# Edge-softmax front end of the GAT layer: destination-score scan and most of the running-maximum work moved between the source-score picks, with more columns fetched by indirect gather

A Trainium2 kernel in raw Bass, reviewed for correctness before it was run.

## The reference

~~~python
import numpy as np
import jax
import jax.numpy as jnp
def _softmax(x, axis=-1):
    return jax.nn.softmax(x, axis=axis)
def _gelu(x):
    return jax.nn.gelu(x, approximate=True)
def _silu(x):
    return jax.nn.silu(x)
def _sigmoid(x):
    return jax.nn.sigmoid(x)
def _layernorm(x, axis=-1, eps=1e-05):
    m = jnp.mean(x, axis=axis, keepdims=True)
    v = jnp.var(x, axis=axis, keepdims=True)
    return (x - m) / jnp.sqrt(v + eps)
def _scatter_add(tgt, idx, src, axis=0):
    return tgt.at[idx].add(src)
def _segment_sum(src, seg, n):
    return jax.ops.segment_sum(src, seg, n)
kernel_name = 'mk_gnn_preln_d2_gnn_r8_27dfb2'
def setup_inputs(seed: int=0):
    np.random.seed(seed)
    _w = jnp.asarray
    def _rec_inputs():
        import jax
        import jax.numpy as jnp
        _gk = jax.random.key(seed)
        x = -0.0002117 + 1 * jax.random.normal(jax.random.fold_in(_gk, 1), (6250, 512), jnp.float32)
        src = jax.random.randint(jax.random.fold_in(_gk, 2), (100000,), 0, 6250, jnp.int32)
        dst = jnp.minimum((6250 * jax.random.uniform(jax.random.fold_in(_gk, 3), (100000,)) ** 2.0).astype(jnp.int32), 49999)
        _o = jnp.argsort(dst, stable=True)
        src = src[_o]
        dst = dst[_o]
        return (x, src, dst)
    x, src, dst = _rec_inputs()
    def _L0_gnn_setup():
        import jax, jax.numpy as jnp
        import numpy as np
        N = 6250
        E = 50000
        IN_FEATS = 512
        HEADS = 8
        OUT_FEATS = 64
        NEG_SLOPE = 0.2
        key = jax.random.key(seed)
        ks = jax.random.split(key, 12)
        HF = HEADS * OUT_FEATS
        s = 1.0 / np.sqrt(IN_FEATS)
        inp = {'feat': jax.random.normal(ks[0], (N, IN_FEATS), dtype=jnp.float32), 'src': jax.random.randint(ks[1], (E,), 0, N, dtype=jnp.int32), 'dst': jax.random.randint(ks[2], (E,), 0, N, dtype=jnp.int32), 'W_src': jax.random.normal(ks[3], (IN_FEATS, HF), dtype=jnp.float32) * s, 'b_src': jax.random.normal(ks[4], (HF,), dtype=jnp.float32) * 0.01, 'W_dst': jax.random.normal(ks[5], (IN_FEATS, HF), dtype=jnp.float32) * s, 'b_dst': jax.random.normal(ks[6], (HF,), dtype=jnp.float32) * 0.01, 'W_val': jax.random.normal(ks[7], (IN_FEATS, HF), dtype=jnp.float32) * s, 'b_val': jax.random.normal(ks[8], (HF,), dtype=jnp.float32) * 0.01, 'attn_l': jax.random.normal(ks[9], (HEADS, OUT_FEATS), dtype=jnp.float32) * 0.1, 'attn_r': jax.random.normal(ks[10], (HEADS, OUT_FEATS), dtype=jnp.float32) * 0.1}
        return inp
    _L0_gnn_all = _L0_gnn_setup()
    _L0_gnn_in = {k: v for k, v in _L0_gnn_all.items() if k in ('W_src', 'b_src', 'W_dst', 'b_dst', 'W_val', 'b_val', 'attn_l', 'attn_r')}
    del _L0_gnn_all
    def _L1_gnn_setup():
        import jax, jax.numpy as jnp
        import numpy as np
        N_NODES = 6250
        N_EDGES = 50000
        D = 512
        SELF_LOOP_W = 2.0
        def _gcn_layer(x, W, b, src, dst, n_nodes):
            h = x @ W
            ones = jnp.ones(src.shape[0], dtype=h.dtype)
            deg = jax.ops.segment_sum(ones, dst, num_segments=n_nodes) + SELF_LOOP_W
            dinv = jnp.where(deg > 0, jax.lax.rsqrt(deg), 0.0)
            norm = dinv[src] * dinv[dst]
            msgs = h[src] * norm[:, None]
            agg = jax.ops.segment_sum(msgs, dst, num_segments=n_nodes)
            agg = agg + h * (SELF_LOOP_W * dinv * dinv)[:, None]
            return agg + b
        key = jax.random.key(seed)
        k0, k1, k2, k3 = jax.random.split(key, 4)
        t_rep = jax.random.normal(k0, (N_NODES, D), dtype=jnp.float32)
        edge_index = jax.random.randint(k1, (2, N_EDGES), 0, N_NODES, dtype=jnp.int64)
        W1 = jax.random.normal(k2, (D, D), dtype=jnp.float32) / np.sqrt(D).astype(np.float32)
        b1 = jnp.zeros((D,), jnp.float32)
        W2 = jax.random.normal(k3, (D, D), dtype=jnp.float32) / np.sqrt(D).astype(np.float32)
        b2 = jnp.zeros((D,), jnp.float32)
        return {'t_rep': t_rep, 'edge_index': edge_index, 'W1': W1, 'b1': b1, 'W2': W2, 'b2': b2}
    _L1_gnn_all = _L1_gnn_setup()
    _L1_gnn_in = {k: v for k, v in _L1_gnn_all.items() if k in ('W1', 'b1', 'W2', 'b2')}
    del _L1_gnn_all
    return {'x': x, 'src': src, 'dst': dst, 'L0_gnn_W_src': _L0_gnn_in['W_src'], 'L0_gnn_b_src': _L0_gnn_in['b_src'], 'L0_gnn_W_dst': _L0_gnn_in['W_dst'], 'L0_gnn_b_dst': _L0_gnn_in['b_dst'], 'L0_gnn_W_val': _L0_gnn_in['W_val'], 'L0_gnn_b_val': _L0_gnn_in['b_val'], 'L0_gnn_attn_l': _L0_gnn_in['attn_l'], 'L0_gnn_attn_r': _L0_gnn_in['attn_r'], 'L1_gnn_W1': _L1_gnn_in['W1'], 'L1_gnn_b1': _L1_gnn_in['b1'], 'L1_gnn_W2': _L1_gnn_in['W2'], 'L1_gnn_b2': _L1_gnn_in['b2']}
def reference(x, src, dst, L0_gnn_W_src, L0_gnn_b_src, L0_gnn_W_dst, L0_gnn_b_dst, L0_gnn_W_val, L0_gnn_b_val, L0_gnn_attn_l, L0_gnn_attn_r, L1_gnn_W1, L1_gnn_b1, L1_gnn_W2, L1_gnn_b2):
    import jax
    import jax.numpy as jnp
    def _L0_gnn_ref(feat, src, dst, W_src, b_src, W_dst, b_dst, W_val, b_val, attn_l, attn_r):
        import jax, jax.numpy as jnp
        import numpy as np
        N = 6250
        E = 50000
        IN_FEATS = 512
        HEADS = 8
        OUT_FEATS = 64
        NEG_SLOPE = 0.2
        feat_src = (feat @ W_src + b_src).reshape(N, HEADS, OUT_FEATS)
        feat_dst = (feat @ W_dst + b_dst).reshape(N, HEADS, OUT_FEATS)
        feat_v = (feat @ W_val + b_val).reshape(N, HEADS, OUT_FEATS)
        el = jnp.einsum('nhf,hf->nh', feat_src, attn_l)
        er = jnp.einsum('nhf,hf->nh', feat_dst, attn_r)
        e = el[src] + er[dst]
        e = jnp.where(e >= 0, e, NEG_SLOPE * e)
        e_max = jax.ops.segment_max(e, dst, num_segments=N)
        e_max = jnp.where(jnp.isfinite(e_max), e_max, 0.0)
        exp_e = jnp.exp(e - e_max[dst])
        denom = jax.ops.segment_sum(exp_e, dst, num_segments=N)
        a = exp_e / jnp.maximum(denom[dst], 1e-16)
        msg = feat_v[src] * a[:, :, None]
        rst = jax.ops.segment_sum(msg, dst, num_segments=N)
        return rst.reshape(N, HEADS * OUT_FEATS)
    def _L1_gnn_ref(t_rep, edge_index, W1, b1, W2, b2):
        import jax, jax.numpy as jnp
        import numpy as np
        N_NODES = 6250
        N_EDGES = 50000
        D = 512
        SELF_LOOP_W = 2.0
        def _gcn_layer(x, W, b, src, dst, n_nodes):
            h = x @ W
            ones = jnp.ones(src.shape[0], dtype=h.dtype)
            deg = jax.ops.segment_sum(ones, dst, num_segments=n_nodes) + SELF_LOOP_W
            dinv = jnp.where(deg > 0, jax.lax.rsqrt(deg), 0.0)
            norm = dinv[src] * dinv[dst]
            msgs = h[src] * norm[:, None]
            agg = jax.ops.segment_sum(msgs, dst, num_segments=n_nodes)
            agg = agg + h * (SELF_LOOP_W * dinv * dinv)[:, None]
            return agg + b
        src, dst = (edge_index[0], edge_index[1])
        x = _gcn_layer(t_rep, W1, b1, src, dst, N_NODES)
        x = jax.nn.relu(x)
        x = _gcn_layer(x, W2, b2, src, dst, N_NODES)
        x = jax.nn.relu(x)
        return x
    edge_index = jnp.stack([src, dst])
    h = jnp.maximum(_layernorm(x, axis=-1), 0.0)
    x = x + _L0_gnn_ref(h, src, dst, L0_gnn_W_src, L0_gnn_b_src, L0_gnn_W_dst, L0_gnn_b_dst, L0_gnn_W_val, L0_gnn_b_val, L0_gnn_attn_l, L0_gnn_attn_r)
    h = jnp.maximum(_layernorm(x, axis=-1), 0.0)
    x = x + _L1_gnn_ref(h, edge_index, L1_gnn_W1, L1_gnn_b1, L1_gnn_W2, L1_gnn_b2)
    return x
_drawn_inputs = setup_inputs
def setup_inputs(seed=0):
    import zlib
    import numpy as np
    out = dict(_drawn_inputs(seed))
    spreads = {'L1_gnn_b1': (0.0, 0.1), 'L1_gnn_b2': (0.0, 0.1)}
    factors = {'L0_gnn_b_src': 8.0,
     'L0_gnn_W_dst': 2.978,
     'L0_gnn_b_dst': 8.0,
     'L0_gnn_b_val': 6.481,
     'L0_gnn_attn_r': 2.827}
    for name, (base, spread) in spreads.items():
        noise = np.random.default_rng([zlib.crc32(name.encode()), seed]).standard_normal(out[name].shape)
        drawn = base * np.exp(spread * noise) if base else spread * noise
        out[name] = jnp.asarray(drawn.astype(out[name].dtype))
    for name, factor in factors.items():
        out[name] = (out[name] * factor).astype(out[name].dtype)
    return out
~~~

## The kernel before

This version passed the check below.

Parts that the change does not touch are left out, as marked.

~~~python
import numpy as np
import concourse.bass as bass
from concourse import mybir
from contextlib import ExitStack
F32 = mybir.dt.float32
BF16 = mybir.dt.bfloat16
F16 = mybir.dt.float16
I32 = mybir.dt.int32
ALU = mybir.AluOpType
ACT = mybir.ActivationFunctionType
AX = mybir.AxisListType
ds = bass.ds
P = 128
N, E, D, H = 6250, 100000, 512, 8
F = D // H
KC = D // P
TILES = -(-N // P)
NP = TILES * P
LAST = N - (TILES - 1) * P
J = -(-E // P)
EP = J * P
SLOTS = 8
BANKS = 4
SUMS = 8
HOTS = 8
AW = D
# ... lines 27 to 35 left out
CUT = Cut(2)
CHUNK_BLOCKS = -(-J // P)
UNITS = J // 2
RING = (6, 12)
SIXTH = -(-2 ** 16 // 6)
TWELFTH = -(-2 ** 16 // 12)
GE = CUT.edges
GROUPS = CUT.groups
SP = CUT.steps
XL = 8
OS = 8
EARLY_X1 = 12
GROUP = 4
ENDS = 16
LAG = 2
OFFS = 8
WORD = 1023
MSGS = 5
BEHIND = 4
GAT_SUMS = 6
WB = 12
ROW = 391
ROWS = EP // ROW
SEEK = 7
GROUPED = (0, 8, 24, TILES)
XACT = 3
AHEAD = 8
GCOLS = 18
PCOLS = J - GCOLS
PB = -(-PCOLS // P)
Q = 4
ZW = 184
KT = 4
NA = -(-TILES // KT)
EARLY = GCOLS
V1 = 14
V_AT = (V1 + 11, V1 + 19, V1 + 29)
EXP_AT = (V1 + 25, V1 + 25)
W_AT = (V1 + 32, V1 + 32, V1 + 33, V1 + 33, V1 + 34, V1 + 34, TILES, TILES)
HT = 4
ER_LOAD = 104
W_EXTRA = 2 * GE * H
XR = 4
SHORT = 3
SETTLED = UNITS
BIG = 1e38
EPS = 1e-5
SLOPE = 0.2
class Step:
    def __init__(self, k, j, count, inner, turn=None):
        self.k, self.j, self.count, self.inner, self.turn = k, j, count, inner, turn
    def live(self, lag=0):
        return self.inner or 0 <= self.k - lag < self.count
    def past(self, n, lag=0):
        return self.inner or self.k - lag >= n
def pipelined(eng, count, unroll, lag, body, tail=0):
    lo = -(-(lag + unroll) // unroll) * unroll
    hi = lo + (count - tail - lo) // unroll * unroll
    for k in range(lo):
        body(Step(k, k % unroll, count, False, k // unroll))
    if hi > lo:
        with eng.Fori(0, (hi - lo) // unroll) as i:
            for j in range(unroll):
                body(Step(i * unroll + (lo + j), j, count, True, i + lo // unroll))
    for k in range(max(lo, hi), count + lag):
        body(Step(k, k % unroll, count, False, k // unroll))
def build(nc, x, src, dst, W_src, b_src, W_dst, b_dst, W_val, b_val, attn_l, attn_r, W1, b1, W2, b2, out):
    ctx = ExitStack()
    with ctx:
        def sb(name, shape, dt=F32):
            return ctx.enter_context(nc.sbuf_tensor(name, shape, dt))
        def ps(name, shape):
            return ctx.enter_context(nc.psum_tensor(name, shape, F32))
        def sem(name):
            return ctx.enter_context(nc.semaphore(name))
        def dram(name, shape, dt=F32):
            return nc.dram_tensor(name, shape, dt, kind="Internal").ap()
# ... lines 113 to 128 left out
        big = sb("big", [P, TILES * (D + H)])
        edge = sb("edge", [P, 2 * J * H])
        rows_wmat = sb("rows_wmat", [P, SLOTS * AW + KC * (D + 2 * H)])
        rows_w = rows_wmat[:, 0:SLOTS * AW].rearrange("p (s n) -> p s n", n=AW)
# ... lines 133 to 163 left out
        drel = sb("drel", [P, 2 * SP])
        slot_i = sb("slot_i", [1, 8 + CUT.blocks * P], I32)
        hist = sb("hist", [P, TILES])
        dinv = sb("dinv", [P, TILES])
        ind = sb("ind", [P, TILES])
        small = sb("small", [P, 8, TILES])
        er_idx = sb("er_idx", [P, TILES], I32)
        den_idx = sb("den_idx", [P, TILES], I32)
        zeros = sb("zeros", [P, ZW])[:, :]
        need_row = src_flat[0:1, 0:SP // 2]
        slot_row = [src_flat[0:1, SP // 2 + n * SP:SP // 2 + (n + 1) * SP] for n in range(2)]
        edgecols_i = sb("edgecols_i", [P, 2], I32)
        edgecols = sb("edgecols", [P, 2])
        stepcols = sb("stepcols", [P, 6, CUT.blocks])
        tail_st = sb("tail_st", [P, 2, H])
        carry = sb("carry", [P, H])
        hots = sb("hots", [P, HOTS * 2 * P])
        el = edge[:, 0:J * H].rearrange("p (j h) -> p j h", h=H)
        top = edge[:, J * H:2 * J * H].rearrange("p (j h) -> p j h", h=H)
        w_step = edge[:, 0:SP * 2 * H].rearrange("p (w q) -> p w q", q=2 * H)
        w_rows = edge[:, SP * 2 * H:SP * 2 * H + 2 * GE * H].rearrange("p (b n) -> p b n", b=2)
        w_row_of = [w_rows[:, b, :] if b < 2 else None for b in range(CUT.blocks)]
        msgs = edge[:, SP * 2 * H:SP * 2 * H + MSGS * 2 * AW].rearrange("p (m c n) -> p m c n", m=MSGS, n=AW)
        gcn_ring = edge[:, 0:2 * RING[1] * D].rearrange("p (s n) -> p s n", n=D)
        xr_ring = edge[:, 0:XR * D].rearrange("p (s n) -> p s n", n=D)
        rden = big[:, TILES * D:TILES * (D + H)].rearrange("p (t h) -> p t h", h=H)
        eler = eler_hots[:, :].rearrange("p (t q) -> p t q", q=2 * H)
        onehot = hots[:, :].rearrange("p (b c n) -> p b c n", b=HOTS, c=2)
        group_hots = hots[:, :].rearrange("p (g e n) -> p g e n", g=HOTS // GROUP, n=P)
        dist = eler_hots[:, 0:4 * P].rearrange("p (b c n) -> p b c n", b=2, c=2)
        stat = big[:, TILES * D:TILES * (D + 6)].rearrange("p (t s) -> p t s", s=6)
        ln = small[:, 0:4, :]
        iota_i = small[:, 4:7, :].rearrange("p s t -> p (s t)")[:, 0:P].bitcast(I32)
        W_src_sb = wmat[:, :, 0:D]
        rows = rows_w[:, :, 0:D]
        setup = edge[:, J * H + J:J * H + J + (KC + 4) * D].rearrange("p (s n) -> p s n", n=D)
        W_dst_sb = setup[:, 0:KC, :]
        attn_sb = setup[:, KC:KC + 2, :]
        bsd_sb = setup[:, KC + 2:KC + 4, :]
        seek_ring = edge[:, J * H + J:J * H + J + 2 * SEEK * ROW].bitcast(I32).rearrange("p (s n) -> p s n", n=ROW)
        lasts_i = ends_row[:, 0:ROWS - 1]
        lasts = slot_i[0:1, 0:ROWS - 1].bitcast(F32)
# ... lines 206 to 209 left out
        def x1_buffer(t):
            t = t % EARLY_X1
            return rows[:, t, :] if t < 8 else wmat[:, t - 8, 0:D]
        class Region:
            def __init__(self, ap):
                self.ap, self.at = ap, 0
            def __call__(self, n):
                self.at += n
                assert self.at <= self.ap.shape[1]
                return self.ap[:, self.at - n:self.at]
        part = Region(edge[:, :])
        fold = part(2 * KC * D).rearrange("p (s k n) -> p s k n", s=2, k=KC)
        bfold = part(2 * D).rearrange("p (s n) -> p s n", s=2)
        g_i = [src_group[0:1, 0:GROUPS], src_group[0:1, GROUPS:2 * GROUPS]]
        part = Region(edge[:, 0:PCOLS * H])
        g_row = part(2 * CUT.blocks * P)[0:1, :].rearrange("p (s g) -> p s g", s=2)
        below = part(SEEK * (ROW // 2 + 1)).bitcast(BF16).rearrange("p (s n) -> p s n", s=SEEK)
        g_first = stepcols[:, 2, :]
        g_val = stepcols[:, 3, :].bitcast(BF16).rearrange("p (g v) -> p g v", v=2)
        part = Region(edge[:, J * H:2 * J * H])
        dst_i = part(J).bitcast(I32)
        blk_i = part(J).bitcast(I32)
        blk_f = part(J)
        low_i = part(J).bitcast(I32)
        low_f = part(J)
        src_hot = part(KT * Q * P).bitcast(BF16).rearrange("p (b k n) -> p b k n", b=2, k=KT)
        part = Region(rows_w[:, 2:6, :].rearrange("p s n -> p (s n)"))
        low_all = part(4 * Q * P // 2).bitcast(F16).rearrange("p (b n) -> p b n", b=4)
        picked = part(2 * Q * NA * H).rearrange("p (b q h a) -> p b q h a", b=2, q=Q, h=H)
        a_hot = part(2 * Q * NA).rearrange("p (b q a) -> p b q a", b=2, q=Q)
        part = Region(big[:, :])
        er = part(J * H).rearrange("p (j h) -> p j h", h=H)
        dst_f = part(J)
        cont = part(J + 1)
        pen = part(J + 1)
        carry_row = part(3 * (P + 1))[0:H, :].rearrange("p (s n) -> p s n", s=3)
        pen_head, pen_tail = part(J), part(J)
        scanned = part.at
        ht_ring = part(HT * D).rearrange("p (s n) -> p s n", s=HT)
        ringed = part.at
        halves = [slice(half * (J // 2), (half + 1) * (J // 2)) for half in range(2)]
        for b in range(2):
            w_row_of[2 + b] = big[:, ringed + b * GE * H:ringed + (b + 1) * GE * H]
        dst_i_of = part(CUT.blocks * GE).bitcast(I32).rearrange("p (b e) -> p b e", e=GE)
        src_i_of = part(CHUNK_BLOCKS * P).bitcast(I32)
        b_f = part(2 * D).rearrange("p (b n) -> p b n", b=2)
        src_far = part(Q * P).bitcast(F16).rearrange("p (b n) -> p b n", b=2)
        el_parts = part(3 * NA * KT * H // 2).bitcast(BF16).rearrange("p (s k h a) -> p s k h a", s=3, k=KT, h=H)
        el_rest = part(TILES * H).rearrange("p (t h) -> p t h", h=H)
        low_T = part(PB * P // 2).bitcast(F16).rearrange("p (b n) -> p b n", n=P)
        step_of = part(CUT.blocks * P).bitcast(I32)
        g_from = part(CUT.blocks ** 2 * P // 2).bitcast(BF16).rearrange("p (g n) -> p g n", n=CUT.blocks * P)
        def low_blocks():
            whole, rest = divmod(PCOLS, P)
            blocks = [((misc, hist_ps)[lo // BANKS], lo, min(BANKS, whole - lo), P) for lo in range(0, whole, BANKS)]
            return blocks + [(sum_ps[0], whole, 1, rest)] * (rest > 0)
        def ht_out(slot):
            return rows[:, (4, 5, 0, 1)[slot], :]
# ... lines 268 to 290 left out
        far_dist, far_set = sem("far_dist"), sem("far_set")
        er_kept, er_first_in, w_placed_odd = map(sem, ("er_kept", "er_first_in", "w_placed_odd"))
        el_kept, er_zeroed, v_sum, v_set, step_of_set = map(sem, (
            "el_kept", "er_zeroed", "v_sum", "v_set", "step_of_set"))
        wval_in, fold_loads = fold_in, 6
        v_kept = [sem("v_kept0"), sem("v_kept1")]
        el_in = [sem("el_in0"), sem("el_in1")]
        stepdst_in = sem("stepdst_in")
        er_in, w_kept = map(sem, ("er_in", "w_kept"))
        er_scattered = [sem("er_scattered0"), sem("er_scattered1")]
        w_in = [sem(f"w_in{k}") for k in range(CUT.blocks)]
# ... lines 302 to 304 left out
        w_turned, w_placed, big_zeroed = map(sem, ("w_turned", "w_placed", "big_zeroed"))
        low_kept, src_hot_set, el_summed, a_hot_set, el_masked, el_picked = map(sem, (
            "low_kept", "src_hot_set", "el_summed", "a_hot_set", "el_masked", "el_picked"))
        low_in = [sem(f"low_in{b}") for b in range(4)]
        ht_kept, low_before = low_in, [16 * len(range(n, TILES, HT)) for n in range(HT)]
        gcn_rows_in = [sem(f"gcn_rows_in{u}") for u in range(RING[1] // 2)]
        gat_rows_in = [sem(f"gat_rows_in{u}") for u in range(RING[0])]
        agg = []
        for n, (name, c) in enumerate((("gat", 0), ("gcn1", 1), ("gcn2", 1))):
            units = RING[c]
            agg.append(dict(
                units=units, told=1 + c,
                rows_in=(gat_rows_in, gcn_rows_in)[c],
                rows_before=[32 * (n == 2) * sum(1 for g in range(UNITS) if g % units // 2 == u) for u in range(units // 2)]
                if c else [0] * units,
                rows_ready=sem(f"{name}_rows_ready"),
                dist_set=sem(f"{name}_dist_set"), onehot_set=sem(f"{name}_onehot_set"),
# ... lines 322 to 340 left out
        def slot_total(t, par, per=16):
            return (t - par) * (per // 2) + per
        def all_landed(eng, pair, count):
            for b in range(2):
                n = sum(1 for k in range(count) if k // AHEAD % 2 == b)
# ... lines 346 to 363 left out
        def _(dve):
            def did(ins):
                prep[0] += 1
                ins.then_inc(dve_prep, 1)
                dve.wait_ge(dve_prep, prep[0])
            def issue(ins):
                prep[0] += 1
                ins.then_inc(dve_prep, 1)
            def settle():
                dve.wait_ge(dve_prep, prep[0])
            def turned():
                pe_steps[0] += 1
# ... lines 376 to 501 left out
            did(dve.scalar_tensor_tensor(small[:, 1, :], row_of, float(ROW), in_row, ALU.mult, ALU.add))
            marks["pos"] = prep[0]
            dve.wait_ge(edges_in, 16)
            did(dve.tensor_scalar(low_i[:, 0:PCOLS], src_flat[:, 0:PCOLS], KT * P - 1, None, ALU.bitwise_and))
            did(dve.tensor_copy(low_f[:, 0:PCOLS], low_i[:, 0:PCOLS]))
            marks["low"] = prep[0]
            dve.wait_ge(dst_in, 16)
            did(dve.tensor_copy(dst_f, dst_i))
            dve.wait_ge(borders_in, 32)
            did(dve.tensor_copy(edgecols[:, :], edgecols_i[:, :]))
            did(dve.tensor_tensor(cont[:, 1:J], dst_f[:, 1:J], dst_f[:, 0:J - 1], ALU.is_equal))
            did(dve.tensor_tensor(cont[:, 0:1], dst_f[:, 0:1], edgecols[:, 0:1], ALU.is_equal))
            did(dve.tensor_tensor(cont[:, J:J + 1], dst_f[:, J - 1:J], edgecols[:, 1:2], ALU.is_equal))
            did(dve.tensor_scalar(pen, cont, -1.0, BIG, ALU.add, ALU.mult))
            issue(dve.tensor_tensor_scan(pen_head, pen[:, 0:J], pen[:, 0:J], 0.0, ALU.min, ALU.min))
            did(dve.tensor_tensor_scan(pen_tail[:, ::-1], pen[:, 1:J + 1][:, ::-1], pen[:, 1:J + 1][:, ::-1], 0.0,
                                       ALU.min, ALU.min))
            turned()
            did(dve.tensor_copy(small[:, 2, :], misc[:, 0:TILES]))
            did(dve.tensor_tensor(small[:, 2, 0:TILES - 1], small[:, 2, 0:TILES - 1], misc[:, P:P + TILES - 1], ALU.add))
            did(dve.tensor_tensor(hist[:, :], small[:, 2, :], small[:, 1, :], ALU.subtract))
            did(dve.tensor_scalar(hist[:, :], hist[:, :], 0.0, None, ALU.max))
            marks["hist"] = prep[0]
            did(dve.tensor_copy(small[:, 0, :], node_i[:, :]))
            did(dve.tensor_tensor(small[:, 3, :], small[:, 1, :], small[:, 0, :], ALU.subtract))
# ... lines 527 to 530 left out
            did(dve.scalar_tensor_tensor(small[:, 5, :], small[:, 1, :], -1.0, hist[:, :], ALU.add, ALU.add))
            did(dve.tensor_scalar(den_idx[:, :], small[:, 5, :], 0.0, None, ALU.max))
            marks["den_idx"] = prep[0]
            did(dve.tensor_scalar(deg, hist[:, :], 2.0, None, ALU.add))
            did(dve.tensor_scalar(eps_deg, hist[:, :], 2.0, EPS, ALU.add, ALU.mult))
            did(dve.tensor_scalar(blk_i[:, 0:PCOLS], src_flat[:, 0:PCOLS], 9, None, ALU.arith_shift_right))
            did(dve.tensor_copy(blk_f[:, 0:PCOLS], blk_i[:, 0:PCOLS]))
            turned()
            for bank, lo, n, rows_in in low_blocks():
                issue(dve.tensor_copy(low_T[0:rows_in, lo:lo + n, :], bank[0:rows_in, 0:n * P].rearrange("p (b n) -> p b n", n=P)))
            settle()
            marks["low_T"] = prep[0]
            dve.wait_ge(step_of_set, 1)
            blocks = CUT.blocks
# ... lines 545 to 548 left out
            for g in range(blocks):
                issue(dve.tensor_scalar(g_from[:, g, :], step_of, g_first[:, g:g + 1], None, ALU.is_ge))
            settle()
            marks["from"] = prep[0]
            turned()
            cols = stepcols[:, :, :]
            did(dve.tensor_copy(cols[:, 0:2, :], tr[1][:, 0:2 * blocks].rearrange("p (b v) -> p v b", v=2)))
            did(dve.tensor_scalar(gidx[:, :], cols[:, 0, :], -1.0, None, ALU.add))
            marks["gidx"] = prep[0]
            did(dve.tensor_scalar(need_i[:, :], cols[:, 0, :], 1.0, float(UNITS), ALU.max, ALU.min))
            did(dve.tensor_scalar(slotcol_i[0][:, :], gidx[:, :], float(SIXTH), None, ALU.mult))
            did(dve.tensor_scalar(slotcol_i[0][:, :], slotcol_i[0][:, :], 16, None, ALU.arith_shift_right))
            did(dve.tensor_copy(cols[:, 4, :], slotcol_i[0][:, :]))
            did(dve.scalar_tensor_tensor(cols[:, 5, :], cols[:, 4, :], -float(RING[0]), cols[:, 0, :], ALU.mult, ALU.add))
            did(dve.tensor_scalar(slotcol_i[0][:, :], cols[:, 5, :], -1.0, float(2 * AW), ALU.add, ALU.mult))
            did(dve.tensor_scalar(slotcol_i[1][:, :], gidx[:, :], float(TWELFTH), None, ALU.mult))
            did(dve.tensor_scalar(slotcol_i[1][:, :], slotcol_i[1][:, :], 16, None, ALU.arith_shift_right))
            did(dve.tensor_copy(cols[:, 4, :], slotcol_i[1][:, :]))
            did(dve.scalar_tensor_tensor(cols[:, 5, :], cols[:, 4, :], -float(RING[1]), cols[:, 0, :], ALU.mult, ALU.add))
            did(dve.tensor_scalar(slotcol_i[1][:, :], cols[:, 5, :], -1.0, float(2 * D), ALU.add, ALU.mult))
            did(dve.tensor_tensor(cols[:, 4, :], cols[:, 1, :], stepf[:, 0:blocks], ALU.add))
            did(dve.tensor_scalar(tile0[:, :], cols[:, 4, :], float(P), None, ALU.mult))
            did(dve.tensor_scalar(cols[:, 5, :], cols[:, 4, :], float(TILES - 1), float(AW), ALU.min, ALU.mult))
            marks["slots"] = prep[0]
            turned()
            did(dve.memset(slot_i[0:1, 0:LAG], 0))
            did(dve.tensor_copy(slot_i[0:1, LAG:LAG + blocks * P], mm[0][0:1, 0:blocks * P]))
            marks["slots_out"] = prep[0]
            def pick(s):
                if s.live(2):
                    g, par = s.k - 2, s.j % 2
                    dve.tensor_tensor(a_hot[:, par, :, :], blk_f[:, ds(g * Q, Q)].unsqueeze(2).to_broadcast([P, Q, NA]),
                                      iota[:, 0:NA].unsqueeze(1).to_broadcast([P, Q, NA]), ALU.is_equal).then_inc(a_hot_set, 1)
                if s.live():
                    g, par = s.k, s.j % 2
                    dve.wait_ge(low_in[s.j], (g - s.j) * 4 + (16 + low_before[s.j]))
                    if s.past(2):
                        dve.wait_ge(el_summed, g - 1)
                    for kt in range(KT - 1):
                        dve.tensor_scalar(src_hot[:, par, kt, :], low_all[:, s.j, :], low_id[:, kt:kt + 1], None,
                                          ALU.is_equal).then_inc(src_hot_set, 1)
                if s.live(2):
                    g, par = s.k - 2, s.j % 2
                    dve.wait_ge(a_hot_set, g + 1)
                    dve.wait_ge(el_summed, g + 1)
                    dve.tensor_tensor(picked[:, par, :, :, :],
                                      sum_ps[(s.j - 2) % 4][:, 0:Q * NA * H].rearrange("p (q h a) -> p q h a", q=Q, h=H),
                                      a_hot[:, par, :, :].unsqueeze(2).to_broadcast([P, Q, H, NA]),
                                      ALU.mult).then_inc(el_masked, 1)
                if s.live(3):
                    g, par = s.k - 3, (s.j - 3) % 2
                    dve.wait_ge(el_masked, g + 1)
                    dve.tensor_reduce(edge[:, ds(g * (Q * H), Q * H)].rearrange("p (q h) -> p q h", h=H),
                                      picked[:, par, :, :, :], AX.X, ALU.add).then_inc(el_picked, 1)
            pipelined(dve, PCOLS // Q, 4, 3, pick)
            dve.wait_ge(el_picked, PCOLS // Q)
            def carries(local, back):
                through = pen_tail[:, 0:1] if back else pen_head[:, J - 1:J]
                for h in range(H):
                    local(h)
                settle()
                issue(dve.tensor_copy(tail_st[:, 0, :], top[:, 0 if back else J - 1, :]))
                did(dve.tensor_copy(tail_st[:, 1, :], through.to_broadcast([P, H])))
                marks.setdefault("ends", []).append(prep[0])
                turned()
                did(dve.tensor_copy(carry_row[:, 0:2, 0:P], misc[0:H, 0:2 * P].rearrange("p (s n) -> p s n", s=2)))
                edge_col = P if back else 0
                did(dve.memset(carry_row[:, 2, edge_col:edge_col + 1], -BIG))
                if back:
                    did(dve.tensor_tensor_scan(carry_row[:, 2, 0:P][:, ::-1], carry_row[:, 1, 0:P][:, ::-1],
                                               carry_row[:, 0, 0:P][:, ::-1], -BIG, ALU.add, ALU.max))
                else:
                    did(dve.tensor_tensor_scan(carry_row[:, 2, 1:P + 1], carry_row[:, 1, 0:P],
                                               carry_row[:, 0, 0:P], -BIG, ALU.add, ALU.max))
                marks.setdefault("carried", []).append(prep[0])
                turned()
                did(dve.tensor_copy(carry[:, :], misc[:, 2 * P:2 * P + H]))
                marks.setdefault("carry_in", []).append(prep[0])
                for h in range(H):
                    issue(dve.scalar_tensor_tensor(top[:, :, h], pen_tail if back else pen_head, carry[:, h:h + 1],
                                                   top[:, :, h], ALU.add, ALU.max))
                settle()
            turns = [("dst", b) for b in range(0, CUT.blocks, 2)] + [("src", b) for b in range(0, CHUNK_BLOCKS, 4)]
            def to_turn(i):
                side, b = turns[i]
                if side == "dst":
                    if b == 0:
                        dve.wait_ge(stepdst_in, 16 * CUT.blocks)
                    for k in range(2):
                        issue(dve.tensor_scalar(b_f[:, i % 2, k * GE:(k + 1) * GE], dst_i_of[:, b + k, :],
                                                tile0[:, b + k:b + k + 1], None, ALU.subtract))
                else:
                    if b == 0:
                        dve.wait_ge(chunks_in, 32)
                    n = min(4, CHUNK_BLOCKS - b) * P
                    issue(dve.tensor_copy(b_f[:, i % 2, 0:n], src_i_of[:, b * P:b * P + n]))
                marks[f"block{i}"] = prep[0]
            def take_turned(i):
                side, b = turns[i]
                turned()
                if side == "dst":
                    got = tr[i % 2][:, :].rearrange("p (b c w) -> p b w c", b=2, c=2)
                    for k in range(2):
                        n_w = min(P, SP - (b + k) * P)
                        at = slice((b + k) * P * 2, ((b + k) * P + n_w) * 2)
                        issue(dve.tensor_copy(drel[:, at].rearrange("p (w c) -> p w c", c=2), got[:, k, 0:n_w, :]))
                else:
                    n = min(D, J - b * P)
                    issue(dve.tensor_copy(src_group[:, b * P:b * P + n], tr[i % 2][:, 0:n]))
            for i in range(2):
                to_turn(i)
            dve.wait_ge(er_in, 16)
            dve.wait_ge(er_first_in, 16)
            for h in range(H):
                issue(dve.tensor_tensor_scan(top[:, :, h], cont[:, 0:J], er[:, :, h], carry[:, h:h + 1], ALU.mult, ALU.add))
            dve.wait_ge(ends_kept, 16)
            for i in range(2):
                take_turned(i)
                to_turn(i + 2)
            settle()
            marks["er"] = prep[0]
            def scores(at):
                did(dve.tensor_tensor(el[:, at, :], el[:, at, :], top[:, at, :], ALU.add))
                did(dve.scalar_tensor_tensor(el[:, at, :], el[:, at, :], SLOPE, el[:, at, :], ALU.mult, ALU.max))
            early, late = slice(0, PCOLS), slice(PCOLS, J)
            scores(early)
            for i in range(2, 4):
                take_turned(i)
            settle()
            marks["tables"] = prep[0]
            for h in range(H):
                issue(dve.tensor_tensor_scan(top[:, early, h], pen[:, early], el[:, early, h], -BIG, ALU.add, ALU.max))
            settle()
            all_landed(dve, el_in, GCOLS)
            scores(late)
            def top_local(h):
                issue(dve.tensor_tensor_scan(top[:, late, h], pen[:, late], el[:, late, h], top[:, PCOLS - 1, h:h + 1],
                                             ALU.add, ALU.max))
            carries(top_local, False)
            marks["top"] = prep[0]
            def back_local(h):
                issue(dve.tensor_tensor_scan(top[:, ::-1, h], pen[:, 1:J + 1][:, ::-1], top[:, ::-1, h], -BIG,
                                             ALU.add, ALU.max))
            carries(back_local, True)
            for half, at in enumerate(halves):
                did(dve.tensor_tensor(el[:, at, :], el[:, at, :], top[:, at, :], ALU.subtract))
                marks[f"arg{half}"] = prep[0]
            dve.wait_ge(std_set, 4)
            did(dve.reciprocal(dinv[:, :], small[:, 6, :]))
            dve.wait_ge(w_exp, 2)
            for h in range(H):
                issue(dve.scalar_tensor_tensor(er[:, :, h], pen_tail, 0.0, el[:, :, h], ALU.is_ge, ALU.mult,
                                               accum_out=tail_st[:, 0, h:h + 1]))
            did(dve.tensor_scalar(tail_st[:, 1, :], pen_head[:, J - 1:J].to_broadcast([P, H]), 0.0, None, ALU.is_ge))
            marks["ends"].append(prep[0])
            turned()
            did(dve.tensor_copy(carry_row[:, 0:2, 0:P], misc[0:H, 0:2 * P].rearrange("p (s n) -> p s n", s=2)))
            did(dve.memset(carry_row[:, 2, 0:1], 0.0))
            did(dve.tensor_tensor_scan(carry_row[:, 2, 1:P + 1], carry_row[:, 1, 0:P], carry_row[:, 0, 0:P],
                                       0.0, ALU.mult, ALU.add))
            marks["carried"].append(prep[0])
            turned()
            did(dve.tensor_copy(carry[:, :], misc[:, 2 * P:2 * P + H]))
            for h in range(H):
                issue(dve.tensor_tensor_scan(er[:, :, h], cont[:, 0:J], el[:, :, h], carry[:, h:h + 1], ALU.mult, ALU.add))
            settle()
            marks["sums"] = prep[0]
            dve.wait_ge(w_kept, 32)
            for b in range(CUT.blocks):
# ... lines 718 to 789 left out
            def begin_tile(s):
                t = s.k
                a_t = acc(t).rearrange("p (h f) -> p h f", f=F)
                dve.wait_ge(den_in[s.j], (t - s.j) * (16 // XR) + 16)
                dve.tensor_scalar(rden[:, t, :], rden[:, t, :], 1e-16, None, ALU.max).then_inc(rden_set, 1)
                wait_alone("dve", dve, rden_set, 2 * t + 1)
                dve.reciprocal(rden[:, t, :], rden[:, t, :]).then_inc(rden_set, 1)
# ... lines 797 to 848 left out
            def rectify(t):
                dve.tensor_scalar(acc(t), acc(t), dinv[:, t:t + 1], 0.0, ALU.mult, ALU.max).then_inc(relu_set, 1)
            def add_x1(t):
                if t == 0:
# ... lines 853 to 872 left out
        def _(sp):
# ... lines 874 to 955 left out
            def load_low(s):
# ... lines 957 to 959 left out
                if not s.inner and s.k == ER_LOAD:
                    all_landed(sp, er_scattered, TILES)
                    sp.dma_start(er.rearrange("p j h -> p (j h)"),
                                 er_tab[0:EP, :].rearrange("(p j) h -> p (j h)", j=J)).then_inc(er_in, 16)
                sp.dma_start(low_all[:, s.j, :], low_tab[ds(s.k * Q, Q), :].rearrange("q n -> (q n)").rearrange(
                    "(a n) -> a n", a=1).broadcast_to([P, Q * P])).then_inc(low_in[s.j], 16)
# ... lines 966 to 973 left out
            for half, at in enumerate(halves):
                at = slice(at.start * H, at.stop * H)
                sp.wait_ge(w_exp, half + 1)
                sp.dma_start(by_part[:, at], edge[:, at]).then_inc(w_kept, 16)
            sp.wait_ge(dve_prep, marks["sums"])
            sp.dma_start(sum_tab.rearrange("(p j) h -> p (j h)", j=J), er.rearrange("p j h -> p (j h)")).then_inc(sums_kept, 16)
            sp.wait_ge(tabs_in, 64)
            count_rows(agg[0])
# ... lines 982 to 995 left out
            def residual(s):
# ... lines 997 to 1005 left out
                keep_table(mids[0], h2_tab, s, 5)
            pipelined(sp, TILES, XR, 5, residual, tail=3)
            sp.wait_ge(xb_set, TILES)
            sp.dma_start(bias[:, :], on_all(b1)).then_inc(b_in[0], 16)
# ... lines 1010 to 1015 left out
            def between(s):
                keep_table(mids[1], h3_tab, s, 0)
            pipelined(sp, TILES, 2, 0, between)
            all_kept(sp, mids[1]["kept"])
            sp.wait_ge(b_added, TILES)
# ... lines 1021 to 1025 left out
        def _(pool):
# ... lines 1027 to 1047 left out
            pool.wait_ge(fold_in, 16 * fold_loads)
            for s, w in enumerate((W_src_sb, W_dst_sb)):
                pool.tensor_tensor(bfold[:, s, :], bsd_sb[:, s, :], attn_sb[:, s, :], ALU.mult).then_inc(dve_setup, 1)
                pool.tensor_tensor(fold[:, s, :, :], w[:, :, :], attn_sb[:, s, :].unsqueeze(1).to_broadcast([P, KC, D]),
# ... lines 1052 to 1054 left out
            for g in range(TILES // SEEK):
                pool.wait_ge(dve_prep, marks[f"rows{g}"])
                if g >= 2:
                    pool.wait_ge(counted, SEEK * (g - 1))
                for t in range(g * SEEK, (g + 1) * SEEK):
                    pool.indirect_dma_start(seek_ring[:, t % (2 * SEEK), :], None, by_row, bass.IndirectOffsetOnAxis(
                        ap=er_idx[:, t:t + 1], axis=0)).then_inc(seek_in[g % 2], 16)
            pool.wait_ge(h_set, TILES)
            pool.iota(step_of, pattern=[[1, CUT.blocks * P]], base=0, channel_multiplier=0).then_inc(step_of_set, 1)
            def collect_dst():
                pool.wait_ge(dve_prep, marks["gidx"])
                for b in range(CUT.blocks):
                    pool.indirect_dma_start(dst_i_of[:, b, :], None, dst_rows,
                                            bass.IndirectOffsetOnAxis(ap=gidx[:, b:b + 1], axis=0)).then_inc(stepdst_in, 16)
            pool.wait_ge(el_kept, 16)
            pool.wait_ge(edges_in, 16)
            def collect(lo, hi):
                for n in range(lo, hi):
                    if n % AHEAD == 0 and n >= 2 * AHEAD:
                        pool.wait_ge(el_in[n // AHEAD % 2], n // (2 * AHEAD) * (16 * AHEAD))
                    at = PCOLS + n
                    pool.indirect_dma_start(el[:, at, :], None, el_tab, bass.IndirectOffsetOnAxis(
                        ap=src_flat[:, at:at + 1], axis=0)).then_inc(el_in[n // AHEAD % 2], 16)
            collect(0, EARLY)
            pool.wait_ge(er_idx_set, 1)
            pool.wait_ge(er_zeroed, 16)
            for t in range(TILES):
                if t % AHEAD == 0 and t >= 2 * AHEAD:
                    pool.wait_ge(er_scattered[t // AHEAD % 2], t // (2 * AHEAD) * (16 * AHEAD))
                pool.indirect_dma_start(er_tab, bass.IndirectOffsetOnAxis(ap=er_idx[:, t:t + 1], axis=0),
                                        eler[:, t, H:2 * H], None).then_inc(er_scattered[t // AHEAD % 2], 16)
            collect_dst()
            pool.wait_ge(er_kept, 16)
            pool.wait_ge(dst_in, 16)
            pool.indirect_dma_start(carry[:, :], None, er_node, bass.IndirectOffsetOnAxis(
                ap=dst_i[:, 0:1], axis=0)).then_inc(er_first_in, 16)
            collect(EARLY, GCOLS)
            pool.wait_ge(dve_prep, marks["carry_in"][0])
            pool.memset(big[:, ringed + W_EXTRA:], 0.0).then_inc(big_zeroed, 1)
# ... lines 1094 to 1137 left out
        def _(act):
# ... lines 1139 to 1144 left out
            def deviations(n, at):
                act.wait_ge(ln_set, 9 * n + 7)
                act.activation(ln[:, 3, at], ln[:, 1, at], ACT.Sqrt, bias=epsc[:, 0:1]).then_inc(std_set, 1)
                act.wait_ge(ln_set, 9 * n + 9)
            deviations(0, slice(GROUPED[0], GROUPED[1]))
            for k in range(TILES + 6):
                if k in GROUPED[1:3]:
# ... lines 1152 to 1201 left out
            def exponentials(half):
                at = halves[half]
                act.wait_ge(dve_prep, marks[f"arg{half}"])
                act.activation(el[:, at, :], el[:, at, :], ACT.Exp).then_inc(w_exp, 1)
            def place_odd(n):
                b, lo = divmod(n, 2)
# ... lines 1208 to 1318 left out
        def _(pe):
# ... lines 1320 to 1404 left out
            pe.wait_ge(dve_prep, marks["slots_out"])
            def pick(s):
                g, par, bank = s.k, s.j % 2, s.j
                pe.wait_ge(src_hot_set, (g + 1) * (KT - 1))
                pe.wait_ge(far_set, g + 1)
                if s.past(4):
                    pe.wait_ge(el_masked, g - 3)
                for q in range(Q):
                    for kt in range(KT):
# ... lines 1414 to 1507 left out
_INS = ["x", "src", "dst", "L0_gnn_W_src", "L0_gnn_b_src", "L0_gnn_W_dst", "L0_gnn_b_dst", "L0_gnn_W_val", "L0_gnn_b_val",
        "L0_gnn_attn_l", "L0_gnn_attn_r", "L1_gnn_W1", "L1_gnn_b1", "L1_gnn_W2", "L1_gnn_b2"]
def kernel(**inputs):
# ... lines 1511 to 1514 left out
    for name in _INS:
        a = np.ascontiguousarray(inputs[name])
        arrays[name] = a
        args.append(nc.dram_tensor(name, a.shape, mybir.dt.from_np(a.dtype), kind="ExternalInput").ap())
    out = nc.dram_tensor("out", [N, D], F32, kind="ExternalOutput").ap()
# ... lines 1520 to 1522 left out
~~~

## The change

The change shortens the serial VectorE stretch before the edge softmax. It fetches 154 instead of 18 of the 782 score columns by indirect gathers, which leaves 157 pick steps in place of 191. It unrolls VectorE's pick loop fully and slips the `er` scan, the leaky-ReLU scores and the segmented running maximum of four 124-column parts in between the picks. `top` now shares storage with `er`, so the maximum can be written while the picks still use the second half of `edge`; the load of `er` and the later PE and ScalarE milestones move earlier to match.

~~~diff
--- before.py
+++ after.py
@@ -59,22 +59,32 @@
 SEEK = 7
 GROUPED = (0, 8, 24, TILES)
 XACT = 3
 AHEAD = 8
-GCOLS = 18
+GCOLS = 154
 PCOLS = J - GCOLS
 PB = -(-PCOLS // P)
 Q = 4
 ZW = 184
 KT = 4
 NA = -(-TILES // KT)
-EARLY = GCOLS
+EARLY = 18
+PACED = 12
 V1 = 14
-V_AT = (V1 + 11, V1 + 19, V1 + 29)
-EXP_AT = (V1 + 25, V1 + 25)
-W_AT = (V1 + 32, V1 + 32, V1 + 33, V1 + 33, V1 + 34, V1 + 34, TILES, TILES)
+V_AT = (V1 + 5, V1 + 13, V1 + 25)
+EXP_AT = (V1 + 20, V1 + 21)
+W_AT = (V1 + 31, V1 + 31, V1 + 32, V1 + 32, V1 + 33, V1 + 33, TILES, TILES)
 HT = 4
-ER_LOAD = 104
+ER_LOAD = 24
+ER_SCAN = 40
+ER_GAP = 3
+PARTS = 4
+PART = PCOLS // Q // (PARTS + 1)
+PER = 2
+PART_LEN = 2 + H // PER
+PART_AT = []
+for part in range(PARTS):
+    PART_AT.append(max((part + 1) * PART + 4, PART_AT[-1] + PART_LEN if part else ER_SCAN + H * ER_GAP))
 W_EXTRA = 2 * GE * H
 XR = 4
 SHORT = 3
 SETTLED = UNITS
@@ -178,9 +188,8 @@
         tail_st = sb("tail_st", [P, 2, H])
         carry = sb("carry", [P, H])
         hots = sb("hots", [P, HOTS * 2 * P])
         el = edge[:, 0:J * H].rearrange("p (j h) -> p j h", h=H)
-        top = edge[:, J * H:2 * J * H].rearrange("p (j h) -> p j h", h=H)
         w_step = edge[:, 0:SP * 2 * H].rearrange("p (w q) -> p w q", q=2 * H)
         w_rows = edge[:, SP * 2 * H:SP * 2 * H + 2 * GE * H].rearrange("p (b n) -> p b n", b=2)
         w_row_of = [w_rows[:, b, :] if b < 2 else None for b in range(CUT.blocks)]
         msgs = edge[:, SP * 2 * H:SP * 2 * H + MSGS * 2 * AW].rearrange("p (m c n) -> p m c n", m=MSGS, n=AW)
@@ -238,8 +247,9 @@
         picked = part(2 * Q * NA * H).rearrange("p (b q h a) -> p b q h a", b=2, q=Q, h=H)
         a_hot = part(2 * Q * NA).rearrange("p (b q a) -> p b q a", b=2, q=Q)
         part = Region(big[:, :])
         er = part(J * H).rearrange("p (j h) -> p j h", h=H)
+        top = er
         dst_f = part(J)
         cont = part(J + 1)
         pen = part(J + 1)
         carry_row = part(3 * (P + 1))[0:H, :].rearrange("p (s n) -> p s n", s=3)
@@ -573,8 +583,36 @@
             turned()
             did(dve.memset(slot_i[0:1, 0:LAG], 0))
             did(dve.tensor_copy(slot_i[0:1, LAG:LAG + blocks * P], mm[0][0:1, 0:blocks * P]))
             marks["slots_out"] = prep[0]
+            def scores(at):
+                did(dve.tensor_tensor(el[:, at, :], el[:, at, :], er[:, at, :], ALU.add))
+                did(dve.scalar_tensor_tensor(el[:, at, :], el[:, at, :], SLOPE, el[:, at, :], ALU.mult, ALU.max))
+            def top_local(h, at):
+                start = top[:, at.start - 1, h:h + 1] if at.start else -BIG
+                issue(dve.tensor_tensor_scan(top[:, at, h], pen[:, at], el[:, at, h], start, ALU.add, ALU.max))
+            def between_picks(k):
+                h, rest = divmod(k - ER_SCAN, ER_GAP)
+                if rest == 0 and 0 <= h < H:
+                    if h == 0:
+                        dve.wait_ge(er_in, 16)
+                        dve.wait_ge(er_first_in, 16)
+                    issue(dve.tensor_tensor_scan(er[:, :, h], cont[:, 0:J], er[:, :, h], carry[:, h:h + 1], ALU.mult, ALU.add))
+                for part, first_k in enumerate(PART_AT):
+                    at = slice(part * PART * Q, (part + 1) * PART * Q)
+                    n = k - first_k
+                    if n == 0:
+                        dve.wait_ge(el_picked, (part + 1) * PART)
+                        settle()
+                        issue(dve.tensor_tensor(el[:, at, :], el[:, at, :], er[:, at, :], ALU.add))
+                    if n == 1:
+                        settle()
+                        issue(dve.scalar_tensor_tensor(el[:, at, :], el[:, at, :], SLOPE, el[:, at, :], ALU.mult, ALU.max))
+                    if n == 2:
+                        settle()
+                    if 2 <= n < PART_LEN:
+                        for h in range((n - 2) * PER, (n - 1) * PER):
+                            top_local(h, at)
             def pick(s):
                 if s.live(2):
                     g, par = s.k - 2, s.j % 2
                     dve.tensor_tensor(a_hot[:, par, :, :], blk_f[:, ds(g * Q, Q)].unsqueeze(2).to_broadcast([P, Q, NA]),
@@ -599,9 +637,10 @@
                     g, par = s.k - 3, (s.j - 3) % 2
                     dve.wait_ge(el_masked, g + 1)
                     dve.tensor_reduce(edge[:, ds(g * (Q * H), Q * H)].rearrange("p (q h) -> p q h", h=H),
                                       picked[:, par, :, :, :], AX.X, ALU.add).then_inc(el_picked, 1)
-            pipelined(dve, PCOLS // Q, 4, 3, pick)
+                between_picks(s.k)
+            pipelined(dve, PCOLS // Q, 4, 3, pick, tail=PCOLS // Q)
             dve.wait_ge(el_picked, PCOLS // Q)
             def carries(local, back):
                 through = pen_tail[:, 0:1] if back else pen_head[:, J - 1:J]
                 for h in range(H):
@@ -656,37 +695,20 @@
                     n = min(D, J - b * P)
                     issue(dve.tensor_copy(src_group[:, b * P:b * P + n], tr[i % 2][:, 0:n]))
             for i in range(2):
                 to_turn(i)
-            dve.wait_ge(er_in, 16)
-            dve.wait_ge(er_first_in, 16)
-            for h in range(H):
-                issue(dve.tensor_tensor_scan(top[:, :, h], cont[:, 0:J], er[:, :, h], carry[:, h:h + 1], ALU.mult, ALU.add))
+            last_part = slice(PARTS * PART * Q, J)
+            all_landed(dve, el_in, GCOLS)
+            scores(last_part)
             dve.wait_ge(ends_kept, 16)
             for i in range(2):
                 take_turned(i)
                 to_turn(i + 2)
-            settle()
-            marks["er"] = prep[0]
-            def scores(at):
-                did(dve.tensor_tensor(el[:, at, :], el[:, at, :], top[:, at, :], ALU.add))
-                did(dve.scalar_tensor_tensor(el[:, at, :], el[:, at, :], SLOPE, el[:, at, :], ALU.mult, ALU.max))
-            early, late = slice(0, PCOLS), slice(PCOLS, J)
-            scores(early)
             for i in range(2, 4):
                 take_turned(i)
             settle()
             marks["tables"] = prep[0]
-            for h in range(H):
-                issue(dve.tensor_tensor_scan(top[:, early, h], pen[:, early], el[:, early, h], -BIG, ALU.add, ALU.max))
-            settle()
-            all_landed(dve, el_in, GCOLS)
-            scores(late)
-            def top_local(h):
-                issue(dve.tensor_tensor_scan(top[:, late, h], pen[:, late], el[:, late, h], top[:, PCOLS - 1, h:h + 1],
-                                             ALU.add, ALU.max))
-            carries(top_local, False)
-            marks["top"] = prep[0]
+            carries(lambda h: top_local(h, last_part), False)
             def back_local(h):
                 issue(dve.tensor_tensor_scan(top[:, ::-1, h], pen[:, 1:J + 1][:, ::-1], top[:, ::-1, h], -BIG,
                                              ALU.add, ALU.max))
             carries(back_local, True)
@@ -1069,8 +1091,10 @@
             pool.wait_ge(el_kept, 16)
             pool.wait_ge(edges_in, 16)
             def collect(lo, hi):
                 for n in range(lo, hi):
+                    if n >= EARLY:
+                        pool.wait_ge(el_masked, n - EARLY + PACED)
                     if n % AHEAD == 0 and n >= 2 * AHEAD:
                         pool.wait_ge(el_in[n // AHEAD % 2], n // (2 * AHEAD) * (16 * AHEAD))
                     at = PCOLS + n
                     pool.indirect_dma_start(el[:, at, :], None, el_tab, bass.IndirectOffsetOnAxis(
~~~

## The check

The check is the build for the chip, then a run in the instruction-level simulator with its race detector on. The run must end, and the outputs must be finite and agree with the reference within bounds. The ways it can end:

A. it passes
B. a data race: two accesses to the same memory (SBUF, PSUM or DRAM) that nothing orders, a PSUM bank conflict among them
C. a semaphore race: a wait that different increments can meet, or an increment or clear that is not ordered with a wait and can change what the wait sees
D. deadlock or hang: instructions wait on each other for ever, whether the build finds the cycle, the simulator stops, or the run times out
E. NaN or inf turns up in an output or on the way
F. wrong values: finite, but they differ from the reference by more than the check allows
G. a read of memory that was never written or still holds another tile's data, or an access out of bounds
H. the build refuses the kernel: no space, an operand or instruction that the hardware rules do not allow, or a check of the builder such as low-precision accumulation
I. the chip stops the program with an error

## The review, before the run

**Constants.** J = 782, so PCOLS = 628, there are 157 picks and PB = 5. PART = 31 and PART_LEN = 6. PART_AT comes out as 64, 70, 97, 128. The last part's work ends at k = 133, and the loop runs to k = 159. `tail=PCOLS // Q` gives lo = 8 and hi = 0, so no `Fori` is emitted. Every `s.k` is therefore a Python integer, and the `prep[0]` counts inside `between_picks` are exact.

**Aliasing `top = er`.** This is the obvious suspicion.
- The in-place `er` scans are issued at k = 40, 43, …, 61.
- Part 0 at k = 64 calls `settle()` before `el += er`. Steps n = 1 and n = 2 settle again before `top_local` overwrites that part of `er`.
- Later parts of `er` are untouched until their own scores have read them. `scores(last_part)` reads columns 496..781, which no earlier `top_local` wrote.
- The start value `top[:, at.start - 1, h:h + 1]` was settled by the next part's n = 0..2. Parts 0 and 1 do not interleave (64 + 6 = 70).
- `er` is rewritten as masked sums only after both `arg` subtractions went through `did`.
- The in-place scan form was already used by `back_local`.

The waits matter because the Trainium skill (VectorE: DVE Perf Modes) says the pipeline drain does not make a same-engine read-after-write safe. They are present.

**Picked columns.** The waits on `el_picked` are 31, 62, 93 and 124. At k = 64, 70, 97 and 128 the reduces already issued number 62, 68, 95 and 126, so none can hang. 31·Q = 124 columns matches each slice.

**`er` load at k = 24.** SP waits for all `er_scattered`. Pool reaches the scatters after `collect(0, EARLY)`, which has no `el_masked` wait, so no cycle forms. `er_first_in` also precedes the paced gathers, so VectorE's wait at k = 40 is met. The branch needs step 24 outside the `Fori`. The call to `pipelined` is not shown. Both 104 and 24 fit a tail derived from ER_LOAD.

**Pacing and `el_in`.** The largest wait is 153 − 18 + 12 = 147, against 157 increments. At n = 144 `el_in[0]` must reach 9·128, exactly the nine earlier groups. At n = 152 `el_in[1]` must also reach 9·128. The totals are 80 and 74 DMAs, and `all_landed` computes both. Each wait needs every earlier DMA on its semaphore, so no partial counts can satisfy it.

**Gather destinations.** The early gathers now write `edge[5024:5168]`, which overlaps the tail of `bfold` (4096..5119). Pool first waits for `el_kept`. The stored el needs the folded biases, so the reads of `bfold` should come first by data flow. `g_row` and `below` need 2396 of 5024 columns. Parts write columns 0..495, disjoint from the gathers at 628 and up.

**Low table.** 628 = 4·128 + 116, so `low_blocks()` uses `misc` and `sum_ps[0]`, and `hist_ps` drops out. VectorE copies only `rows_in` rows. Padded sources (partition 127, column 686 on) were already gathered before, so the indices are valid.

**Milestones.** PE's forward and backward carry at 19 and 27 precede ScalarE's exponentials at 34 and 35. These precede the sums at 39 and the placements from 45. The order is the same as before.

**Numerics.** The segmented maximum uses the same operations and the same −BIG start, only split differently. Gathered scores are exact copies.

**Least trust.** `need_row` and `slot_row` lie on partition 0 of `src_flat`, whose columns 646..781 the late gathers now read until about pick 149. The load of those rows is not shown. If it was ordered only behind `er_scattered`, it would now race. The empty `collect(EARLY, GCOLS)` in the old code suggests late gathers were once allowed for. Lesser doubts are unseen readers of `marks["er"]` or `marks["top"]`, and unseen fixed tile positions against the new V_AT and W_AT.

A 73%, B 9%, C 1%, D 7%, E 1%, F 3%, G 2%, H 4%, I 0%
Forecast: A

## The result

The version passed the check.

## An earlier try

An earlier version of this change failed with a data race:

~~~text
PsumBankConflict: PSUM bank conflict (core 0): DVE READ(misc) and the earlier PE WRITE(misc) both use PSUM bank 7, partitions 0-31, and nothing orders them: the earlier instruction is PE instruction #8106 and engine DVE is only synchronized with PE instructions through #8101. Two engines may not access one 2048-byte PSUM bank within the same 32-partition quadrant at the same time, reads included and whether or not their bytes overlap (here partitions 0-7 on PE and 0-7 on DVE): the bank is one single-ported RAM per partition and the hardware does not arbitrate. On trn2 the NEFF runs to completion and NRT reports TRAINIUM_NC_ERROR_TYPE_PSUM_COLLISION (NRT_EXEC_COMPLETED_WITH_ERR, code 1004), a colliding read can return corrupted data and a colliding Activation or DVE write is mostly dropped; measured for every pairing of a PE write, an Activation read or write and a DVE read or write in one block, clean across quadrants and across banks. Order the two with a semaphore wait, or put them on different banks. (neuron-cc's scheduler fences such pairs, in a pass concourse does not run; Tile serializes the accesses to each PSUM bank.)
[cut]
~~~

From that version to this one:

~~~diff
--- before.py
+++ after.py
@@ -697,24 +697,23 @@
             for i in range(2):
                 to_turn(i)
             last_part = slice(PARTS * PART * Q, J)
             all_landed(dve, el_in, GCOLS)
             scores(last_part)
             dve.wait_ge(ends_kept, 16)
             for i in range(2):
                 take_turned(i)
                 to_turn(i + 2)
-            settle()
-            carries(lambda h: top_local(h, last_part), False)
             for i in range(2, 4):
                 take_turned(i)
             settle()
             marks["tables"] = prep[0]
+            carries(lambda h: top_local(h, last_part), False)
             def back_local(h):
                 issue(dve.tensor_tensor_scan(top[:, ::-1, h], pen[:, 1:J + 1][:, ::-1], top[:, ::-1, h], -BIG,
                                              ALU.add, ALU.max))
             carries(back_local, True)
             for half, at in enumerate(halves):
                 did(dve.tensor_tensor(el[:, at, :], el[:, at, :], top[:, at, :], ALU.subtract))
                 marks[f"arg{half}"] = prep[0]
             dve.wait_ge(std_set, 4)
             did(dve.reciprocal(dinv[:, :], small[:, 6, :]))
~~~

## Why

**Order of the PE hand-offs.** The earlier try decides this one. VectorE receives the PE results discussed here through `turned()`. Its first line, `pe_steps[0] += 1`, counts calls in VectorE's code order; the rest of its body is left out. The reading here is that each call waits for the next PE step in a fixed list.

The passing version consumes the steps in this order: `take_turned` 0 and 1, `take_turned` 2 and 3, then the forward `carries` and the backward `carries`. The version before the change used the same order.

The earlier try called the forward `carries` before `take_turned(2)` and `take_turned(3)`. Its two `turned()` calls then took the counts of two block turns. The VectorE copy `did(dve.tensor_copy(carry_row[:, 0:2, 0:P], misc[0:H, 0:2 * P]...` could therefore run before PE had finished the step that fills `misc`.

The tool reports this picture. VectorE reads `misc` on partitions 0-7 (H is 8), PE writes the same bank, and VectorE is "only synchronized with PE instructions through #8101" while the write is #8106. The extra `settle()` in that try did not help, because it waits only on `dve_prep`, which VectorE itself increments. Moving the one call back and dropping that `settle()` is the whole printed difference, and the result changed from the race to a pass.

**`top` sharing storage with `er`.** The eight in-place `er` scans run at k = 40, 43, …, 61. `PART_AT` is 64, 70, 97, 128. Part 0 starts after the last scan because of the term `ER_SCAN + H * ER_GAP`. Without it part 0 would start at k = 35 and read `er` before `dve.wait_ge(er_in, 16)` at k = 40 (not run).

Each part calls `settle()` before adding `er`, before the leaky ReLU, and before `top_local` overwrites that slice. The last slice, columns 496 to 781, is read as `er` by `scores(last_part)` before any `top_local` writes it.

**Start values of the split maximum.** `top[:, at.start - 1, h:h + 1]` is the last column of the part before. `PART_AT[-1] + PART_LEN` keeps part 1 at 70 instead of 66. Part 0's last scans come at k = 69, and part 1 settles at k = 70, 71 and 72 before its first scan. At 66, part 1's scans for heads 6 and 7 at k = 71 would follow part 0's at k = 69 with no `settle()` between, just the waits inside `pick` (not run).

**Trace-time counts.** `between_picks` needs integer steps and exact `prep[0]` values. `tail=PCOLS // Q` makes lo = 8 and hi = 0, so no `Fori` is emitted. With the default tail the loop would cover steps 8 to 155. Those `Step` objects carry a loop expression as `k`, so the comparisons with step numbers would no longer select single trips (not run).

**Waits that could hang.** VectorE waits for `er_in` and `er_first_in` at k = 40. In Pool's code the scatters and the `er_first_in` gather stand before `collect(EARLY, GCOLS)`. Of the two `collect` calls only that later one waits on `el_masked`, so the pacing closes no cycle there. Its largest wait is 153 − 18 + 12 = 147 of 157 increments.

**Not settled.** The body of `turned()`, the PE step list and the uses of `V_AT`, `EXP_AT` and `W_AT` are left out. The same holds for what orders SP's use of `need_row` and `slot_row` against the late gathers. For these the pass and, on the order of the PE steps, the earlier try are all the evidence shown; no run with a part removed is shown.

## On a chip

Nothing shown was run on a chip. The tool message and the Trainium skill's page "PSUM — Partial Sum Buffer" both say that simultaneous accesses by two engines to one bank and quadrant are not arbitrated there, so the `misc` hand-offs must hold under chip timing on the semaphore order alone. How the 154 gathers, of which the last 136 are paced by `PACED`, overlap with the picks on a chip is not shown by any run.

## The review in hindsight

The forecast was right. The main work was the section "Aliasing `top = er`" together with the step numbers 64, 70, 97, 128. It placed the `er` scans, the scores and the maxima in order and, for the four parts, pointed to the `settle()` calls between them. The counts for `el_picked`, `el_in` and the pacing wait were also worked out and hold.

There is one real gap. The change rearranged the region that holds `take_turned(2)`, `take_turned(3)` and the forward `carries`, and the review never checked that the order of `turned()` calls was kept. The earlier try failed exactly there. Its share for B was explained by "`need_row` and `slot_row` lie on partition 0 of `src_flat`", not by a PSUM hand-off. The check was possible from the print: `pe_steps[0] += 1` is a counter, and the diff shows both call orders side by side.

The milestone line "PE's forward and backward carry at 19 and 27" assigns meanings to `V_AT` entries whose use is left out. It is a plausible reading, stated as fact.

## What to carry to other kernels

Where one engine takes another's results through a running step count, moving a consumer past another consumer shifts which step each wait stands for. Before accepting such a move, list the hand-offs in code order on both engines and compare them one by one. A wait on an engine's own completion counter does not replace the lost order, as the extra `settle()` in the failing try showed.
